# A change to a kernel

A Trainium2 kernel in raw Bass. Each change is traced through the code before it is run; then its result is given, and at the end why.

## The inputs

From the reference program:

~~~python
kernel_name = 'mk_dlrm_tower_d1_rec_r8_df1f7a'
~~~

The reference program's inputs, by name, type and shape:

~~~text
r_dense_t: float32 [2048, 256]
ids: int32 [2048, 26]
tbl_0: float32 [12500, 64]
tbl_1: float32 [1250, 64]
tbl_2: float32 [125000, 64]
tbl_3: float32 [1250, 64]
tbl_4: float32 [1000, 64]
tbl_5: float32 [12500, 64]
tbl_6: float32 [1000, 64]
tbl_7: float32 [12500, 64]
tbl_8: float32 [125000, 64]
tbl_9: float32 [1000, 64]
tbl_10: float32 [1250, 64]
tbl_11: float32 [1000, 64]
tbl_12: float32 [1250, 64]
tbl_13: float32 [1000, 64]
tbl_14: float32 [1000, 64]
tbl_15: float32 [12500, 64]
tbl_16: float32 [125000, 64]
tbl_17: float32 [12500, 64]
tbl_18: float32 [12500, 64]
tbl_19: float32 [1000, 64]
tbl_20: float32 [1000, 64]
tbl_21: float32 [12500, 64]
tbl_22: float32 [1000, 64]
tbl_23: float32 [1000, 64]
tbl_24: float32 [1000, 64]
tbl_25: float32 [12500, 64]
W_top1: float32 [768, 512]
b_top1: float32 [512]
W_top2: float32 [512, 256]
b_top2: float32 [256]
W_top3: float32 [256, 1]
L0_rec_Wd: float32 [128, 256]
L0_rec_gd: float32 [128]
L0_rec_bd: float32 [128]
L0_rec_Ws: float32 [128, 64]
L0_rec_gs: float32 [128]
L0_rec_bs: float32 [128]
L0_rec_Wsi: float32 [32, 26]
L0_rec_gsi: float32 [32]
L0_rec_bsi: float32 [32]
L0_rec_Wl: float32 [512, 528]
L0_rec_gl: float32 [512]
L0_rec_bl: float32 [512]
~~~

## The kernel

This version passes the check below. Parts that the changes do not touch are left out, as marked.

~~~python
import numpy as np
import concourse.bass as bass
from concourse import mybir
from contextlib import ExitStack
VOCABS = [12500, 1250, 125000, 1250, 1000, 12500, 1000, 12500, 125000, 1000, 1250, 1000, 1250,
          1000, 1000, 12500, 125000, 12500, 12500, 1000, 1000, 12500, 1000, 1000, 1000, 12500]
B, NS, D, E, P, KD = 2048, 26, 64, 128, 32, 256
OUT_LN, DIMS, H1, H2 = 512, 384, 512, 256
TB = 128
NT = B // TB
J = 4
G = TB // J
CH = 4
GC = G // CH
JN = J * NS
JP = J * P
W34 = P + 2
TW = J * W34
NPAIR = NS // 2
EPS = 1e-5
N_EXT = P + 2
K4 = N_EXT + P // 2
# ... lines 23 to 31 left out
def build(nc, ids, tables, dT, WdT, gd, bd, Ws, gs, bs, WsiT, gsi, bsi, WlT, glc, blc,
# ... lines 33 to 37 left out
    X = mybir.AxisListType.X
    ctx = ExitStack()
    with ctx:
        def sb(name, shape, dt=fp32):
            return ctx.enter_context(nc.sbuf_tensor(name, shape, dt))
# ... lines 43 to 46 left out
        ident = sb("ident", [128, 128])
        ones = sb("ones", [128, 128])
        avg = sb("avg", [128, 128])
        eps = sb("eps", [128, 2])
# ... lines 51 to 55 left out
        lhs0 = sb("lhs0", [128, E])
        lhs1 = sb("lhs1", [128, E])
        wsi4 = sb("wsi4", [JN, P])
        wsisum = sb("wsisum", [JN, 1])
        mixw = sb("mixw", [JN, J, P])
# ... lines 61 to 75 left out
        w1 = sb("w1", [128, 5, H1])
        w2 = sb("w2", [128, 4, H2])
        w3 = sb("w3", [128, 2])
        b1 = sb("b1", [128, 4])
        b2 = sb("b2", [128, 2])
        dt_all = sb("dt_all", [128, 2, B])
# ... lines 82 to 84 left out
        xrstd = sb("xrstd", [TB, NT])
        xr = sb("xr", [TB, 2, 4, E])
        x_all = sb("x_all", [E, B])
        sx_all = sb("sx_all", [TB, NT])
        idx_all = sb("idx_all", [TB, NT, NS], i32)
        idx = [sb(f"idx{v}", [TB, NS], i32) for v in range(2)]
        e_sb = [sb(f"e_sb{v}", [TB, NS * D]) for v in range(2)]
        eT = sb("eT", [128, NPAIR, TB])
        ege = sb("ege", [TB, NS, D])
# ... lines 94 to 100 stand in the diff
        sq = sb("sq", [E, 2, 512])
        ssq = sb("ssq", [E, 2, 16])
        sd2 = sb("sd2", [E, 2, 16])
        rstd2 = sb("rstd2", [E, 2, 16])
        T = sb("T", [E, G, TW])
        zs = [sb(f"zs{v}", [JP, G, W34]) for v in range(2)]
        zb = [sb(f"zb{v}", [TB, P, W34]) for v in range(2)]
        cz = sb("cz", [TB, 5 * 128])
        xt = sb("xt", [128, 5, TB])
# ... lines 110 to 114 left out
        hT = sb("hT", [128, 3, 2, TB])
        h1T = sb("h1T", [128, 4, 2 * TB])
        h2T = sb("h2T", [128, 2, 2 * TB])
        y_sb = sb("y_sb", [1, B])
        pA = ps("pA", [128, 2, 512])
        pM = ps("pM", [128, 512])
        pY = ps("pY", [128, 2, 512])
        pZ = ps("pZ", [128, 4, 256])
        pW = ps("pW", [128, 512])
# ... lines 124 to 131 left out
        late_dve = sem("late_dve")
# ... lines 133 to 143 left out
        sp_step = sem("sp_step")
# ... lines 145 to 147 left out
        gathered = [sem(f"gathered{v}") for v in range(2)]
# ... lines 149 to 151 left out
        ege_ready = sem("ege_ready")
        var1_ready = sem("var1_ready")
        sd1_ready = sem("sd1_ready")
        scaled = sem("scaled")
        es_stored = [sem(f"es_stored{v}") for v in range(2)]
        en_loaded = [sem(f"en_loaded{v}") for v in range(2)]
        mix_full = sem("mix_full")
        m_ready = sem("m_ready")
        y_full = sem("y_full")
# ... lines 161 to 164 left out
        t_ready = sem("t_ready")
        xcol_ready = sem("xcol_ready")
        z_full = sem("z_full")
# ... lines 168 to 170 left out
        zb_loaded = [sem(f"zb_loaded{v}") for v in range(2)]
        cz_dve = sem("cz_dve")
        cz_act = sem("cz_act")
        pair_full = sem("pair_full")
        xt_ready = sem("xt_ready")
# ... lines 176 to 181 left out
        hT_ready = sem("hT_ready")
        h1_full = sem("h1_full")
        h1_ready = sem("h1_ready")
        h2_full = sem("h2_full")
        h2_ready = sem("h2_ready")
        top_full = sem("top_full")
        y_ready = sem("y_ready")
        y_stored = sem("y_stored")
# ... lines 190 to 209 stand in the diff
            return bass.AP(tensor=base.tensor, offset=base.offset + size * W34, ap=[base.ap[0]] + free)
        early_dmas = [
            (ws[:, :], Ws), (vecs[:, 2:3], gs), (lhs0[D:D + 1, :], bs), (lhs1[0:1, :], bs),
            (wsi4[0:NS, :], WsiT), (wsi4[NS:2 * NS, :], WsiT), (wsi4[2 * NS:3 * NS, :], WsiT),
            (wsi4[3 * NS:4 * NS, :], WsiT),
        ]
        dense_dmas = [(wd[:, :, :], WdT.rearrange("(k p) e -> p k e", p=128)), (vecs[:, 0:1], gd), (vecs[:, 1:2], bd)]
        late_dmas = [
# ... lines 218 to 222 left out
            (w1[:, 0:3, :], W1[0:DIMS, :].rearrange("(k p) m -> p k m", p=128)),
            (w1[:, 3:5, :], W1[OUT_LN:OUT_LN + KD, :].rearrange("(k p) m -> p k m", p=128)),
            (w2[:, :, :], W2.rearrange("(k p) m -> p k m", p=128)),
            (w3[:, :], W3c), (b1[:, :], b1c), (b2[:, :], b2c),
        ]
        W_EARLY, W_DENSE, W_LATE = (16 * len(dmas) for dmas in (early_dmas, dense_dmas, late_dmas))
        XC = B // 512
        def x_bank(c):
# ... lines 231 to 236 stand in the diff
            sp.wait_ge(consts_ready, 1)
            for dst, src in early_dmas:
                sp.dma_start(dst, src).then_inc(w_early, 16)
            for dst, src in dense_dmas:
                sp.dma_start(dst, src).then_inc(w_dense, 16)
            for h in range(2):
                half = slice(B // 2 * h, B // 2 * (h + 1))
                sp.dma_start(dt_all[:, :, half], dT[:, half].rearrange("(k p) b -> p k b", p=128))\
                    .then_inc(dt_in[h], 16)
            for dst, src in late_dmas:
                sp.dma_start(dst, src).then_inc(w_late, 16)
            def tile(i, u):
                t = 2 * i + u
                v = 1 - u
                if exists(t - 1):
                    sp.wait_ge(zs_act, 32 * t)
                    sp.wait_ge(zs_dve, 32 * t)
                    sp.sem_inc(sp_step, 1)
                    sp.dma_start(z_dram[bass.ds(t - 1, 1)].rearrange("o g j p q -> (o j p) g q"),
                                 zs[v][:, :, :]).then_inc(zs_stored[v], 16)
                    sp.wait_ge(zs_stored[v], 16 * (i + u))
                    sp.sem_inc(sp_step, 1)
                    if later(t - 2):
                        sp.wait_ge(cz_dve, 7 * (t - 2))
                        sp.sem_inc(sp_step, 1)
                        sp.wait_ge(cz_act, 2 * (t - 2))
                    sp.sem_inc(sp_step, 1)
                    sp.dma_start(zb[v][:, :, :],
# ... lines 265 to 275 stand in the diff
                    sp.sem_inc(sp_step, 1)
                    sp.dma_start(en_sb[v][:, :, :],
                                 e_dram[bass.ds(t + 1, 1)].rearrange("o (g k) d -> (o k) g d", k=JN))\
                      .then_inc(en_loaded[v], 16)
            tiles(sp, tile)
            sp.wait_ge(y_ready, NT // 2)
            sp.dma_start(y_out.rearrange("b o -> o b"), y_sb[:, :]).then_inc(y_stored, 16)
            sp.wait_ge(y_stored, 16)
        @block.gpsimd
        def _(pool):
            nc.gpsimd.memset(ident[:, :], 0.0).then_inc(prep_pool, 1)
# ... lines 287 to 290 left out
            nc.gpsimd.affine_select(out=blockmask[:, :], in_=blockmask[:, :], compare_op=ALU.is_ge, fill=0.0,
                                    base=0, pattern=[[-NS, J]], channel_multiplier=1).then_inc(prep_pool, 1)
            pool.wait_ge(prep_pool, 4)
            nc.gpsimd.affine_select(out=blockmask[:, :], in_=blockmask[:, :], compare_op=ALU.is_ge, fill=0.0,
                                    base=NS - 1, pattern=[[NS, J]], channel_multiplier=-1).then_inc(prep_pool, 1)
            pool.wait_ge(ids_in, 16)
            def gather(i, v):
                t = 2 * i + v
                if later(16 * NS * i):
                    pool.wait_ge(gathered[v], 16 * NS * i)
# ... lines 301 to 308 stand in the diff
                        out=e_sb[v][:, n * D:(n + 1) * D], out_offset=None, in_=tables[n],
                        in_offset=bass.IndirectOffsetOnAxis(ap=idx[v][:, n:n + 1], axis=0))\
                        .then_inc(gathered[v], 16)
            gather(0, 0)
            gather(0, 1)
            with pool.Fori(1, NT // 2) as i:
# ... lines 315 to 317 left out
        def _(pe):
            mm = nc.tensor.matmul
# ... lines 320 to 322 left out
            mm(pW[:, 0:D], avg[:, :], ws[:, :], start=True, stop=True).then_inc(prep_pe, 1)
# ... lines 324 to 332 left out
            for c in range(XC + 2):
                if c < XC:
                    pe.wait_ge(dt_in[2 * c // XC], 16)
                    for a in range(4):
                        t = 4 * c + a
                        for k in range(2):
                            last = mm(x_bank(c)[:, E * a:E * (a + 1)], dt_all[:, k, TB * t:TB * (t + 1)], wd[:, k, :],
                                      start=(k == 0), stop=(k == 1))
                    last.then_inc(x_raw, 1)
                if c >= 2:
# ... lines 343 to 349 left out
                    last.then_inc(x_tr, 1)
            def late():
                pe.wait_ge(w_late, W_LATE)
                pe.wait_ge(late_dve, 1)
                pe.wait_ge(x_out, XC)
                for k in range(5):
                    for h in range(2):
                        last = mm(pM[:, 4 * k + 2 * h:4 * k + 2 * h + 2], selT_sb[:, h, 128 * k:128 * (k + 1)],
                                  gb[:, :], start=True, stop=True)
                last.then_inc(late_pe, 1)
                for t in range(NT):
                    last = mm(pW[:, t:t + 1], x_all[:, TB * t:TB * (t + 1)], ones[:, 0:1], start=True, stop=True)
                last.then_inc(late_pe, 1)
                pe.wait_ge(late_dve, 2)
                for k in range(5):
                    rows = 128 if k < 4 else K4
                    last = mm(pZ[0:K4, 0:2, :], dext[0:rows, k, :], wl[0:rows, k, :], start=(k == 0), stop=(k == 4))
                last.then_inc(late_pe, 1)
            def tile(i, u):
# ... lines 369 to 371 left out
                def z_fill(c, f):
                    tz, c1 = (t, c - 1) if c else (t - 1, CH - 1)
                    if not exists(tz):
                        return
                    if f == 0:
                        pe.wait_ge(t_ready, 8 * tz + 2 * c1 + 2)
                        pe.wait_ge(xcol_ready, 4 * tz + c1 + 1)
                    if later(32 * tz + 8 * c1 + 4 * f):
                        pe.wait_ge(zs_act, 32 * tz + 8 * c1 + 4 * f)
                        pe.wait_ge(zs_dve, 32 * tz + 8 * c1 + 4 * f)
                    for a in range(4):
# ... lines 383 to 404 stand in the diff
                        return
                    if q < 2:
                        pe.wait_ge(et_ready, 4 * s + q + 3)
                    else:
                        pe.wait_ge(ege_ready, 4 * s + q - 1)
                    for a in range(4 * q, min(4 * q + 4, NPAIR)):
# ... lines 411 to 440 stand in the diff
                    last.then_inc(out_full, 1)
                def z_transpose():
                    if not exists(t - 2):
                        return
                    pe.wait_ge(z_ready, t - 1)
                    for k in range(3):
# ... lines 447 to 537 stand in the diff
            def copy(out, in_, **k):
                return nc.scalar.activation(out, in_, ACT.Copy, **k)
            act.wait_ge(w_dense, W_DENSE)
            act.wait_ge(consts_ready, 2)
            for c in range(XC + 1):
                if c < XC:
# ... lines 544 to 549 left out
                    nc.scalar.activation(xsd[:, 4 * c:4 * c + 4], xss[:, 4 * c:4 * c + 4], ACT.Sqrt,
                                         bias=eps[:, 0:1], scale=1.0 / E).then_inc(x_sd, 1)
                if c >= 1:
                    act.wait_ge(x_tr, c)
                    nc.scalar.activation(x_all[:, 512 * (c - 1):512 * c], xt_bank(c - 1)[:, :], ACT.Identity,
                                         bias=vecs[:, 1:2], scale=vecs[:, 0:1]).then_inc(x_out, 1)
            def tile(i, u):
# ... lines 557 to 559 left out
                def z_copy(c, f):
                    tz, c1, w = (t, c - 1, u) if c else (t - 1, CH - 1, v)
                    if not exists(tz):
                        return
                    if c1 == 0 and f == 0 and later(16 * i):
                        act.wait_ge(zs_stored[w], 16 * i)
                    act.wait_ge(z_full, 8 * tz + 2 * c1 + f + 1)
                    g = GC * c1 + 4 * f
                    for j in range(2):
# ... lines 569 to 575 stand in the diff
                    if q == 0 and later(4 * s):
# ... lines 577 to 659 stand in the diff
        @block.vector
        def _(dve):
            V = nc.vector
            chain = [0]
# ... lines 664 to 669 left out
            V.memset(eps[:, 0:1], EPS).then_inc(consts_ready, 1)
# ... lines 671 to 686 left out
            V.tensor_scalar(wscg2[:, :, :], wsc2[:, :, :], vecs[:, 2:3], None, ALU.mult).then_inc(prep_dve, 1)
# ... lines 688 to 691 left out
            V.tensor_scalar(wd[:, 1, :], wd[:, 1, :], wdsum[:, 1:2], None, ALU.add).then_inc(prep_dve, 1)
# ... lines 693 to 707 left out
            for c in range(XC):
                dve.wait_ge(x_sq, c + 1)
                V.tensor_reduce(xss[:, 4 * c:4 * c + 4], xsq[:, c % 2, :, :], X, ALU.add).then_inc(x_ssq, 1)
# ... lines 711 to 720 left out
            def late():
# ... lines 722 to 738 left out
                ins.then_inc(late_dve, 1)
# ... lines 740 to 744 left out
                V.scalar_tensor_tensor(wlg[0:K4, 4, :], wl[0:K4, 4, :], pg[0:K4, 0, 4:5],
                                       pZ[0:K4, 0:2, :].rearrange("p a m -> p (a m)"), ALU.mult, ALU.add)\
                    .then_inc(late_dve, 1)
            def tile(i, u):
# ... lines 749 to 751 left out
                def z_copy(c, f):
                    tz, c1, w = (t, c - 1, u) if c else (t - 1, CH - 1, v)
                    if not exists(tz):
                        return
                    if c1 == 0 and f == 0 and later(16 * i):
                        dve.wait_ge(zs_stored[w], 16 * i)
                    dve.wait_ge(z_full, 8 * tz + 2 * c1 + f + 1)
                    g = GC * c1 + 4 * f
                    for j in range(2, 4):
                        quad = slice(P * j, P * (j + 1))
                        V.tensor_copy(zs[w][quad, g:g + 4, 0:P], pZ[quad, :, quad]).then_inc(zs_dve, 1)
                        V.tensor_copy(zs[w][quad, g:g + 4, P:W34], pZ[quad, :, JP + j:TW:J]).then_inc(zs_dve, 1)
                def ln1_product(q):
                    if not exists(s):
                        return
                    if q == 0:
                        dve.wait_ge(gathered[v], 16 * NS * (i + u + 1))
                    dve.wait_ge(gram_full, 4 * s + q + 1)
                    a, n = 512 * q, min(512, NS * D - 512 * q)
# ... lines 771 to 798 stand in the diff
                    V.tensor_copy(cz[:, 496:512], zb[v][:, 0:16, P]).then_inc(cz_dve, 1)
# ... lines 800 to 806 stand in the diff
                    V.bn_stats(bn6[:, :], pW[:, :]).then_inc(bn_ready, 1)
# ... lines 808 to 813 stand in the diff
                    if later(t - 1):
                        dve.wait_ge(zt_full, t - 1)
                    V.tensor_scalar(z_sb[:, :], pW[:, 0:DIMS], mv[:, 0:1], rstd3[:, 0:1], ALU.subtract, ALU.mult)\
                        .then_inc(z_ready, 1)
                for c in range(CH):
                    n = 4 * t + c
                    z_copy(c, 0)
                    if exists(t):
                        for h in range(2):
                            dve.wait_ge(sq_ready, 2 * n + h + 1)
# ... lines 824 to 831 stand in the diff
                        dve.wait_ge(rstd2_ready, n + 1)
                        if later(8 * t + 2 * c - 6):
                            dve.wait_ge(z_full, 8 * t + 2 * c - 6)
                        for h in range(2):
                            V.tensor_tensor(T[:, GC * c + h:GC * (c + 1):2, 0:JP].rearrange("e k (j p) -> e k j p", p=P),
# ... lines 837 to 851 stand in the diff
    from concourse.bass_utils import run_bass_kernel_spmd as run
    nc = bacc.Bacc("TRN2", target_bir_lowering=False, num_devices=1)
    blocks = pair_blocks()
# ... lines 855 to 889 left out
    e_dram = nc.dram_tensor("e_dram", (NT, TB * NS, D), mybir.dt.float32, kind="Internal").ap()
# ... lines 891 to 894 left out
~~~

## The check

Each version is built for the chip and then run in the instruction-level simulator with its race detector on. The run must end, and the outputs must be finite and agree with the reference within bounds. A version can fail by a data race, a semaphore race, a deadlock, NaN or inf, wrong values, a read of memory that it has not written, or a refusal by the build. The simulator fills memory that was never written with NaN and refuses most reads of bytes that still belong to an earlier tile. The race detector takes semaphore waits and drains, with what follows from them, as order. Queue order serves between TensorE's matmuls and transposes, except in the row-tile case below; on another engine it does not order a compute instruction's write after an earlier compute instruction's read, whatever the distance. It also counts as data races, when nothing orders them, two engines on one PSUM bank and 32-partition quadrant, reads included; two matmuls from different row tiles of one tiling mode into one bank and quadrant; and two Pool instructions in which different Q7 cores both read or both write the same 16 partitions, the cores being counted from each operand's start partition. A wait on an engine's compute instruction covers its earlier compute instructions. Most reads of SBUF or PSUM bytes last written under another tensor's name are refused, padding included.

## Change 1, to the kernel above

~~~diff
--- before.py
+++ after.py
@@ -94,7 +94,7 @@
         var1 = sb("var1", [TB, NS])
         sd1 = sb("sd1", [TB, NS])
         rstd1 = sb("rstd1", [TB, NS])
-        es_sb = [sb(f"es_sb{v}", [TB, NS * D]) for v in range(2)]
+        es_sb = [sb(f"es_sb{v}", [TB, NS, D]) for v in range(2)]
         en_sb = [sb(f"en_sb{v}", [JN, G, D]) for v in range(2)]
         m0 = [sb(f"m0_{v}", [128, 512]) for v in range(2)]
         m1 = [sb(f"m1_{v}", [128, 512]) for v in range(2)]
@@ -190,20 +190,24 @@
         block = ctx.enter_context(nc.Block())
         def exists(t):
             return not isinstance(t, int) or 0 <= t < NT
+        def is_tile(t, k):
+            return isinstance(t, int) and t == k
         def later(n):
             return not isinstance(n, int) or n > 0
         def tiles(eng, tile, late=None):
             tile(-1, 1)
             if late:
                 late()
-            tile(0, 0)
-            tile(0, 1)
-            with eng.Fori(1, NT // 2 - 1) as i:
+            for i in (0, 1):
+                tile(i, 0)
+                tile(i, 1)
+            with eng.Fori(2, NT // 2 - 1) as i:
                 tile(i, 0)
                 tile(i, 1)
             for i in (NT // 2 - 1, NT // 2):
                 tile(i, 0)
                 tile(i, 1)
+            tile(NT // 2 + 1, 0)
         def rects(v, size):
             base = zb[v][:, 0:1, 0:1]
             free = [[2 * size * (W34 + 1), P // (2 * size)]] + ([[W34, size], [1, size]] if size > 1 else [])
@@ -231,6 +235,8 @@
             return (pY if c < 2 else pA)[:, c % 2, :]
         def xt_bank(c):
             return pW if c % 2 else pM
+        def first_bank(m):
+            return (pW, pA[:, 1, :], pA[:, 0, :], pW)[m][:, 0:2 * TB]
         @block.sync
         def _(sp):
             sp.dma_start(idx_all[:, :, :], ids.rearrange("(t p) n -> p t n", p=TB)).then_inc(ids_in, 16)
@@ -265,11 +271,13 @@
                                  z_dram[bass.ds(t - 1, 1)].rearrange("o g j p q -> (o g j) p q"))\
                       .then_inc(zb_loaded[v], 16)
                 if exists(t + 1):
-                    sp.wait_ge(scaled, t + 2)
-                    sp.sem_inc(sp_step, 1)
-                    sp.dma_start(e_dram[bass.ds(t + 1, 1)].rearrange("o (b n) d -> (o b) (n d)", n=NS),
-                                 es_sb[v][:, :]).then_inc(es_stored[v], 16)
-                    sp.wait_ge(es_stored[v], 16 * (i + u + 1))
+                    for h in range(2):
+                        half = slice(NS // 2 * h, NS // 2 * (h + 1))
+                        sp.wait_ge(scaled, 2 * (t + 1) + h + 1)
+                        sp.sem_inc(sp_step, 1)
+                        sp.dma_start(e_dram[bass.ds(t + 1, 1)].rearrange("o (b n) d -> (o b) n d", n=NS)[:, half, :],
+                                     es_sb[v][:, half, :]).then_inc(es_stored[v], 16)
+                    sp.wait_ge(es_stored[v], 32 * (i + u + 1))
                     sp.sem_inc(sp_step, 1)
                     if later(4 * t):
                         sp.wait_ge(mix_full, 4 * t)
@@ -301,8 +309,8 @@
                 nc.gpsimd.tensor_copy(idx[v][:, :], idx_all[:, bass.ds(t, 1), :].rearrange("p o n -> p (o n)"))\
                   .then_inc(idx_ready, 1)
                 pool.wait_ge(idx_ready, t + 1)
-                if later(t - 1):
-                    pool.wait_ge(scaled, t - 1)
+                if later(2 * (t - 1)):
+                    pool.wait_ge(scaled, 2 * (t - 1))
                 pool.sem_inc(pool_step, 1)
                 for n in range(NS):
                     pool.indirect_dma_start(
@@ -383,22 +391,24 @@
                         g = GC * c1 + 4 * f + a
                         last = mm(pZ[:, a, 0:TW], T[:, g, 0:JP], T[:, g, :], start=True, stop=True)
                     last.then_inc(z_full, 1)
-                def ln1_transpose(q):
+                def ln1_transpose(s, w, si, q):
                     if not exists(s):
                         return
                     if q == 0:
-                        pe.wait_ge(gathered[v], 16 * NS * (i + u + 1))
+                        pe.wait_ge(gathered[w], 16 * NS * (si + 1))
                     if q < 2:
                         if later(4 * s):
                             pe.wait_ge(ege_ready, 4 * s)
                         else:
                             pe.wait_ge(x_scaled, XC)
                             pe.wait_ge(prep_dve, 4)
+                        if later(s - 2):
+                            pe.wait_ge(xt_ready, s - 2)
                     else:
                         pe.wait_ge(et_ready, 4 * s + q - 1)
                     for a in range(4 * q, min(4 * q + 4, NPAIR)):
                         last = nc.tensor.transpose(pA[:, q % 2, 128 * (a - 4 * q):128 * (a - 4 * q + 1)],
-                                                   e_sb[v][:, 128 * a:128 * (a + 1)], ident[:, :])
+                                                   e_sb[w][:, 128 * a:128 * (a + 1)], ident[:, :])
                     last.then_inc(tr_full, 1)
                 def ln1_gram(q):
                     if not exists(s):
@@ -411,30 +421,59 @@
                         last = mm(pA[:, q % 2, 128 * (a - 4 * q):128 * (a - 4 * q + 1)], eT[:, a, :], gram[:, :],
                                   start=True, stop=True)
                     last.then_inc(gram_full, 1)
-                def pairs_first():
+                def mix(t, n, c, w, ti):
+                    if not exists(t):
+                        return
+                    if c == 0:
+                        pe.wait_ge(en_loaded[w], 16 * (ti + 1))
+                        if not later(t):
+                            pe.wait_ge(late_dve, 3)
+                    if later(2 * n):
+                        pe.wait_ge(m_ready, 2 * n)
+                    for k in range(4):
+                        g = GC * c + 2 * k
+                        last = mm(pM[:, 128 * k:128 * (k + 1)], en_sb[w][:, g:g + 2, :],
+                                  mixw[:, :, :], start=True, stop=True)
+                    last.then_inc(mix_full, 1)
+                def project(c):
+                    if not exists(t):
+                        return
+                    n = 4 * t + c
+                    pe.wait_ge(m_ready, 2 * n + 2)
+                    for h in range(2):
+                        if later(2 * n + h - 1):
+                            pe.wait_ge(t_ready, 2 * n + h - 1)
+                        if h == 0:
+                            mm(pY[:, 0, :], lhs0[0:D + 1, :], m0[c % 2][0:D + 1, :], start=True, stop=True)\
+                                .then_inc(y_full, 1)
+                        else:
+                            mm(pY[:, 1, :], lhs1[:, :], m1[c % 2][:, :], start=True, stop=True)\
+                                .then_inc(y_full, 1)
+                def pairs():
                     if not exists(t - 1):
                         return
                     pe.wait_ge(cz_dve, 7 * t)
                     pe.wait_ge(cz_act, 2 * t)
+                    if exists(s):
+                        pe.wait_ge(ege_ready, 4 * (s + 1))
                     if u == 1 and exists(t - 3):
-                        pe.wait_ge(h2_ready, 2 * i)
-                    elif later(3 * (t - 1)):
-                        pe.wait_ge(hT_ready, 3 * (t - 1))
-                    for k in range(4):
-                        last = nc.tensor.transpose(pW[:, 128 * k:128 * (k + 1)], cz[:, 128 * k:128 * (k + 1)],
-                                                   ident[:, :])
+                        pe.wait_ge(h1_ready, 4 * (i - 1) + 3)
+                    if u == 0 and exists(t - 4):
+                        pe.wait_ge(h2_ready, 2 * (i - 1))
+                    for k in range(5):
+                        last = nc.tensor.transpose(pA[:, k // 4, 128 * (k % 4):128 * (k % 4 + 1)],
+                                                   cz[:, 128 * k:128 * (k + 1)], ident[:, :])
                     last.then_inc(pair_full, 1)
-                def pairs_second():
-                    if not exists(t - 1):
-                        return
-                    pe.wait_ge(xt_ready, 2 * t - 1)
-                    nc.tensor.transpose(pW[:, 0:128], cz[:, 512:640], ident[:, :]).then_inc(pair_full, 1)
                 def wl_product():
                     if not exists(t - 1):
                         return
-                    pe.wait_ge(xt_ready, 2 * t)
-                    if u == 1 and exists(t - 3):
-                        pe.wait_ge(y_ready, i)
+                    pe.wait_ge(xt_ready, t)
+                    if u == 1 and later(4 * i) and exists(t - 3):
+                        pe.wait_ge(h1_ready, 4 * i)
+                    elif u == 0 and exists(t - 4):
+                        pe.wait_ge(y_ready, i - 1)
+                    elif exists(t - 2):
+                        pe.wait_ge(hT_ready, 3 * (t - 1))
                     for k in range(5):
                         rows = 128 if k < 4 else K4
                         last = mm(pW[:, :], xt[0:rows, k, :], wlg[0:rows, k, :], start=(k == 0), stop=(k == 4))
@@ -447,91 +486,85 @@
                         last = nc.tensor.transpose(pW[:, 128 * k:128 * (k + 1)], z_sb[:, 128 * k:128 * (k + 1)],
                                                    ident[:, :])
                     last.then_inc(zt_full, 1)
-                def mlp_first(half):
+                def mlp_first(m):
                     if not (u == 1 and exists(t - 3)):
                         return
-                    if half == 0:
+                    if m == 0:
                         pe.wait_ge(hT_ready, 3 * (t - 1))
-                    else:
-                        pe.wait_ge(h1_ready, 4 * (i - 1) + 2)
-                    for a in range(2):
-                        m = 2 * half + a
-                        for k in range(5):
-                            rhs = hT[:, k, :, :] if k < 3 else dt_all[:, k - 3, bass.ds(TB * (t - 3), 2 * TB)]
-                            last = mm(pW[:, 256 * a:256 * (a + 1)], w1[:, k, 128 * m:128 * (m + 1)], rhs,
-                                      start=(k == 0), stop=(k == 4))
+                    elif m == 3:
+                        pe.wait_ge(h1_ready, 4 * (i - 1) + 1)
+                    elif exists(s):
+                        pe.wait_ge(ege_ready, 4 * (s + 1))
+                    for k in range(5):
+                        rhs = hT[:, k, :, :] if k < 3 else dt_all[:, k - 3, bass.ds(TB * (t - 3), 2 * TB)]
+                        last = mm(first_bank(m), w1[:, k, 128 * m:128 * (m + 1)], rhs,
+                                  start=(k == 0), stop=(k == 4))
                     last.then_inc(h1_full, 1)
-                def mlp_second():
-                    if not (u == 1 and exists(t - 3)):
-                        return
-                    pe.wait_ge(h1_ready, 4 * i)
-                    for m in range(2):
-                        for k in range(4):
-                            last = mm(pW[:, 256 * m:256 * (m + 1)], w2[:, k, 128 * m:128 * (m + 1)], h1T[:, k, :],
-                                      start=(k == 0), stop=(k == 3))
+                def mlp_second(m):
+                    if not (u == 0 and exists(t - 4)):
+                        return
+                    if m == 0:
+                        pe.wait_ge(h1_ready, 4 * (i - 1))
+                    if exists(s):
+                        pe.wait_ge(ege_ready, 4 * (s + 1))
+                    for k in range(4):
+                        last = mm(pA[:, m, 0:2 * TB], w2[:, k, 128 * m:128 * (m + 1)], h1T[:, k, :],
+                                  start=(k == 0), stop=(k == 3))
                     last.then_inc(h2_full, 1)
                 def mlp_third():
-                    if not (u == 1 and exists(t - 3)):
-                        return
-                    pe.wait_ge(h2_ready, 2 * i)
-                    if exists(t - 1):
-                        pe.wait_ge(xt_ready, 2 * t)
+                    if not (u == 0 and exists(t - 4)):
+                        return
+                    pe.wait_ge(h2_ready, 2 * (i - 1))
+                    if exists(t - 2):
+                        pe.wait_ge(hT_ready, 3 * (t - 1))
                     for k in range(2):
                         last = mm(pW[0:1, 0:256], w3[:, k:k + 1], h2T[:, k, :], start=(k == 0), stop=(k == 1))
                     last.then_inc(top_full, 1)
+                if is_tile(t, -1):
+                    for q in range(4):
+                        ln1_transpose(0, 0, 0, q)
+                if is_tile(t, 0):
+                    mix(0, 0, 0, 0, 0)
                 for c in range(CH):
                     n = 4 * t + c
+                    z_fill(c, 0)
                     if c == 0:
                         z_transpose()
-                    if c == 2:
-                        mlp_second()
-                    if c == 3:
-                        mlp_third()
-                    if exists(t):
-                        if c == 0:
-                            pe.wait_ge(en_loaded[u], 16 * (i + 1))
-                        if c == 0 and not later(t):
-                            pe.wait_ge(late_dve, 3)
-                        if later(2 * n):
-                            pe.wait_ge(m_ready, 2 * n)
-                        for k in range(4):
-                            g = GC * c + 2 * k
-                            last = mm(pM[:, 128 * k:128 * (k + 1)], en_sb[u][:, g:g + 2, :],
-                                      mixw[:, :, :], start=True, stop=True)
-                        last.then_inc(mix_full, 1)
-                    z_fill(c, 0)
-                    if exists(t):
-                        pe.wait_ge(m_ready, 2 * n + 2)
-                        for h in range(2):
-                            if later(2 * n + h - 1):
-                                pe.wait_ge(t_ready, 2 * n + h - 1)
-                            if h == 0:
-                                mm(pY[:, 0, :], lhs0[0:D + 1, :], m0[c % 2][0:D + 1, :], start=True, stop=True)\
-                                    .then_inc(y_full, 1)
-                            else:
-                                mm(pY[:, 1, :], lhs1[:, :], m1[c % 2][:, :], start=True, stop=True)\
-                                    .then_inc(y_full, 1)
+                    project(c)
                     if c == 0:
-                        ln1_transpose(0)
-                        ln1_transpose(1)
-                    if c == 1:
+                        if is_tile(t, 0):
+                            for q in range(4):
+                                ln1_transpose(1, 1, 0, q)
                         ln1_gram(0)
                         ln1_gram(1)
+                    if c == 1:
+                        mlp_first(0)
+                        mlp_second(0)
                     if c == 2:
-                        pairs_first()
+                        mlp_first(2)
+                        mlp_second(1)
                     if c == 3:
+                        if later(t + 1):
+                            ln1_transpose(t + 2, u, i + 1, 0)
+                            ln1_transpose(t + 2, u, i + 1, 1)
                         wl_product()
+                    if c < 3:
+                        mix(t, n + 1, c + 1, u, i)
+                    elif not is_tile(s, 0):
+                        mix(s, n + 1, 0, v, i + u)
                     z_fill(c, 1)
                     if c == 0:
-                        ln1_transpose(2)
-                        ln1_transpose(3)
-                        mlp_first(0)
-                    if c == 1:
                         ln1_gram(2)
                         ln1_gram(3)
+                    if c == 1:
                         mlp_first(1)
                     if c == 2:
-                        pairs_second()
+                        pairs()
+                        mlp_first(3)
+                        mlp_third()
+                    if c == 3 and later(t + 1):
+                        ln1_transpose(t + 2, u, i + 1, 2)
+                        ln1_transpose(t + 2, u, i + 1, 3)
             tiles(pe, tile, late)
         @block.scalar
         def _(act):
@@ -569,7 +602,7 @@
                         quad = slice(P * j, P * (j + 1))
                         copy(zs[w][quad, g:g + 4, 0:P], pZ[quad, :, quad]).then_inc(zs_act, 1)
                         copy(zs[w][quad, g:g + 4, P:W34], pZ[quad, :, JP + j:TW:J]).then_inc(zs_act, 1)
-                def ln1_copy(q):
+                def ln1_copy(s, q):
                     if not exists(s):
                         return
                     act.wait_ge(tr_full, 4 * s + q + 1)
@@ -577,83 +610,107 @@
                         act.wait_ge(gram_full, 4 * s)
                     a, n = 4 * q, min(4, NPAIR - 4 * q)
                     copy(eT[:, a:a + n, :], pA[:, q % 2, 0:128 * n]).then_inc(et_ready, 1)
+                def mixed(t, n, c):
+                    if not exists(t):
+                        return
+                    act.wait_ge(mix_full, n + 1)
+                    if later(2 * (n - 1)):
+                        act.wait_ge(y_full, 2 * (n - 1))
+                    copy(m0[c % 2][0:D, :], pM[0:D, :]).then_inc(m_ready, 1)
+                    copy(m1[c % 2][D:128, :], pM[D:128, :]).then_inc(m_ready, 1)
+                    if later(8 * t + 2 * c - 6):
+                        act.wait_ge(z_full, 8 * t + 2 * c - 6)
+                    copy(T[:, GC * c:GC * (c + 1), JP:JP + J],
+                         x_all[:, bass.ds(TB * t + 32 * c, 32)].rearrange("e (g j) -> e g j", j=J))\
+                        .then_inc(xcol_ready, 1)
+                def relu_first(m):
+                    if not (u == 1 and exists(t - 3)):
+                        return
+                    act.wait_ge(h1_full, 4 * (i - 1) + m + 1)
+                    if m == 0 and later(2 * (i - 1)):
+                        act.wait_ge(h2_full, 2 * (i - 1))
+                    nc.scalar.activation(h1T[:, m, :], first_bank(m), ACT.Relu,
+                                         bias=b1[:, m:m + 1]).then_inc(h1_ready, 1)
+                def relu_second(m):
+                    if not (u == 0 and exists(t - 4)):
+                        return
+                    act.wait_ge(h2_full, 2 * (i - 2) + m + 1)
+                    if m == 0 and later(i - 2):
+                        act.wait_ge(top_full, i - 2)
+                    nc.scalar.activation(h2T[:, m, :], pA[:, m, 0:2 * TB], ACT.Relu,
+                                         bias=b2[:, m:m + 1]).then_inc(h2_ready, 1)
+                if is_tile(t, -1):
+                    for q in range(4):
+                        ln1_copy(0, q)
+                if is_tile(t, 0):
+                    mixed(0, 0, 0)
                 for c in range(CH):
                     n = 4 * t + c
+                    z_copy(c, 0)
                     if c == 0 and exists(t - 2):
                         act.wait_ge(zt_full, t - 1)
-                        if later(2 * (i - 1)):
-                            act.wait_ge(h1_full, 2 * (i - 1))
+                        if later(4 * (i - 1)):
+                            act.wait_ge(h1_full, 4 * (i - 1))
                         for k in range(3):
                             nc.scalar.activation(hT[:, k, u, :], pW[:, 128 * k:128 * (k + 1)], ACT.Identity,
                                                  bias=bl_sb[:, k:k + 1], scale=gl_sb[:, k:k + 1]).then_inc(hT_ready, 1)
-                    if c == 2 and exists(t - 1):
-                        act.wait_ge(zb_loaded[v], 16 * (i + u))
-                        if later(2 * (t - 1)):
-                            act.wait_ge(pair_full, 2 * (t - 1))
-                        copy(cz[:, 0:256].rearrange("b (r c) -> b r c", c=16), zb[v][:, 16:32, 0:16]).then_inc(cz_act, 1)
-                        copy(cz[:, 256:384].rearrange("b (s r c) -> b s r c", r=8, c=8), rects(v, 8)).then_inc(cz_act, 1)
-                    if c == 2 and u == 1 and exists(t - 3):
-                        act.wait_ge(h2_full, i)
-                        if later(i - 1):
-                            act.wait_ge(top_full, i - 1)
-                        for m in range(2):
-                            nc.scalar.activation(h2T[:, m, :], pW[:, 256 * m:256 * (m + 1)], ACT.Relu,
-                                                 bias=b2[:, m:m + 1]).then_inc(h2_ready, 1)
-                    if c == 3 and u == 1 and exists(t - 3):
-                        act.wait_ge(top_full, i)
-                        copy(y_sb[:, bass.ds(TB * (t - 3), 2 * TB)], pW[0:1, 0:256]).then_inc(y_ready, 1)
-                    if exists(t):
-                        act.wait_ge(mix_full, n + 1)
-                        if later(2 * (n - 1)):
-                            act.wait_ge(y_full, 2 * (n - 1))
-                        copy(m0[c % 2][0:D, :], pM[0:D, :]).then_inc(m_ready, 1)
-                        copy(m1[c % 2][D:128, :], pM[D:128, :]).then_inc(m_ready, 1)
-                        if later(8 * t + 2 * c - 6):
-                            act.wait_ge(z_full, 8 * t + 2 * c - 6)
-                        copy(T[:, GC * c:GC * (c + 1), JP:JP + J],
-                             x_all[:, bass.ds(TB * t + 32 * c, 32)].rearrange("e (g j) -> e g j", j=J))\
-                            .then_inc(xcol_ready, 1)
-                    z_copy(c, 0)
                     if exists(t):
                         for h in range(2):
                             act.wait_ge(y_full, 2 * n + h + 1)
                             if later(2 * n + h - 1):
                                 act.wait_ge(ssq_ready, 2 * n + h - 1)
                             nc.scalar.activation(sq[:, h, :], pY[:, h, :], ACT.Square).then_inc(sq_ready, 1)
-                    if c == 0:
-                        ln1_copy(0)
-                        ln1_copy(1)
                     if exists(t):
                         act.wait_ge(ssq_ready, 2 * n + 2)
                         if later(n):
                             act.wait_ge(rstd2_ready, n)
                         nc.scalar.activation(sd2[:, :, :], ssq[:, :, :], ACT.Sqrt, bias=eps[:, 1:2]).then_inc(sd2_ready, 1)
+                    if c == 0 and is_tile(t, 0):
+                        for q in range(4):
+                            ln1_copy(1, q)
+                    if c == 1:
+                        if exists(s):
+                            act.wait_ge(var1_ready, 4 * s + 3)
+                            nc.scalar.activation(sd1[:, :], var1[:, :], ACT.Sqrt, bias=eps[:, 0:1])\
+                                .then_inc(sd1_ready, 1)
+                        relu_first(0)
+                        relu_second(0)
+                    if c == 2:
+                        relu_first(2)
+                        relu_second(1)
+                    if c == 3 and later(t + 1):
+                        ln1_copy(t + 2, 0)
+                        ln1_copy(t + 2, 1)
+                    if c < 3:
+                        mixed(t, n + 1, c + 1)
+                    elif not is_tile(s, 0):
+                        mixed(s, n + 1, 0)
+                    if c == 2 and exists(t - 1):
+                        act.wait_ge(zb_loaded[v], 16 * (i + u))
+                        if later(t - 1):
+                            act.wait_ge(pair_full, t - 1)
+                        copy(cz[:, 0:256].rearrange("b (r c) -> b r c", c=16), zb[v][:, 16:32, 0:16]).then_inc(cz_act, 1)
+                        copy(cz[:, 256:384].rearrange("b (s r c) -> b s r c", r=8, c=8), rects(v, 8)).then_inc(cz_act, 1)
                     if c == 3 and exists(t - 1):
                         act.wait_ge(ln3_ready, 2 * t - 1)
                         nc.scalar.activation(sd3[:, :], mv[:, 1:2], ACT.Sqrt, bias=eps[:, 0:1]).then_inc(sd3_ready, 1)
+                    z_copy(c, 1)
+                    if c == 1:
+                        relu_first(1)
                     if c == 2 and exists(t - 1):
-                        act.wait_ge(pair_full, 2 * t - 1)
+                        act.wait_ge(pair_full, t)
                         if later(t - 1):
                             act.wait_ge(out_full, t - 1)
-                        copy(xt[:, 0:4, :], pW[:, :]).then_inc(xt_ready, 1)
-                    z_copy(c, 1)
-                    if c == 0:
-                        ln1_copy(2)
-                        ln1_copy(3)
-                    if c == 2 and exists(t - 1):
-                        act.wait_ge(pair_full, 2 * t)
-                        copy(xt[0:K4, 4, :], pW[0:K4, 0:128]).then_inc(xt_ready, 1)
-                    if c < 2 and u == 1 and exists(t - 3):
-                        act.wait_ge(h1_full, 2 * (i - 1) + c + 1)
-                        if c == 0 and later(i - 1):
-                            act.wait_ge(h2_full, i - 1)
-                        for a in range(2):
-                            m = 2 * c + a
-                            nc.scalar.activation(h1T[:, m, :], pW[:, 256 * a:256 * (a + 1)], ACT.Relu,
-                                                 bias=b1[:, m:m + 1]).then_inc(h1_ready, 1)
-                    if c == 1 and exists(s):
-                        act.wait_ge(var1_ready, 3 * s + 2)
-                        nc.scalar.activation(sd1[:, :], var1[:, :], ACT.Sqrt, bias=eps[:, 0:1]).then_inc(sd1_ready, 1)
+                        copy(xt[:, :, :].rearrange("p k b -> p (k b)"),
+                             pA[:, :, :].rearrange("p h b -> p (h b)")[:, 0:5 * TB]).then_inc(xt_ready, 1)
+                    if c == 2:
+                        relu_first(3)
+                    if c == 2 and u == 0 and exists(t - 4):
+                        act.wait_ge(top_full, i - 1)
+                        copy(y_sb[:, bass.ds(TB * (t - 4), 2 * TB)], pW[0:1, 0:256]).then_inc(y_ready, 1)
+                    if c == 3 and later(t + 1):
+                        ln1_copy(t + 2, 2)
+                        ln1_copy(t + 2, 3)
             def late():
                 act.wait_ge(w_late, W_LATE)
             tiles(act, tile, late)
@@ -771,28 +828,37 @@
                     flat = ege[:, :, :].rearrange("b n d -> b (n d)")
                     V.tensor_tensor(flat[:, a:a + n], pA[:, q % 2, 0:n], e_sb[v][:, a:a + n], ALU.mult)\
                         .then_inc(ege_ready, 1)
-                def ln1_finish():
+                def ln1_sum(h):
                     if not exists(s):
                         return
+                    half = slice(NS // 2 * h, NS // 2 * (h + 1))
                     dve.wait_ge(ege_ready, 4 * s + 4)
-                    V.tensor_reduce(var1[:, :], ege[:, :, :], X, ALU.add).then_inc(var1_ready, 1)
-                    dve.wait_ge(var1_ready, 3 * s + 1)
+                    V.tensor_reduce(var1[:, half], ege[:, half, :], X, ALU.add).then_inc(var1_ready, 1)
+                def ln1_guard():
+                    if not exists(s):
+                        return
+                    dve.wait_ge(var1_ready, 4 * s + 2)
                     V.tensor_scalar(var1[:, :], var1[:, :], 0.0, None, ALU.max).then_inc(var1_ready, 1)
-                    compact()
+                def ln1_scale():
+                    if not exists(s):
+                        return
                     dve.wait_ge(sd1_ready, s + 1)
                     V.reciprocal(rstd1[:, :], sd1[:, :]).then_inc(var1_ready, 1)
-                    dve.wait_ge(var1_ready, 3 * s + 3)
-                    if later(16 * (i + u)):
-                        dve.wait_ge(es_stored[v], 16 * (i + u))
-                    V.tensor_tensor(es_sb[v][:, :].rearrange("b (n d) -> b n d", d=D),
-                                    e_sb[v][:, :].rearrange("b (n d) -> b n d", d=D),
-                                    rstd1[:, :].unsqueeze(2).to_broadcast([TB, NS, D]), ALU.mult).then_inc(scaled, 1)
+                    dve.wait_ge(var1_ready, 4 * s + 4)
+                    if later(32 * (i + u)):
+                        dve.wait_ge(es_stored[v], 32 * (i + u))
+                    for h in range(2):
+                        half = slice(NS // 2 * h, NS // 2 * (h + 1))
+                        V.tensor_tensor(es_sb[v][:, half, :],
+                                        e_sb[v][:, :].rearrange("b (n d) -> b n d", d=D)[:, half, :],
+                                        rstd1[:, half].unsqueeze(2).to_broadcast([TB, NS // 2, D]), ALU.mult)\
+                            .then_inc(scaled, 1)
                 def compact():
                     if not exists(t - 1):
                         return
                     dve.wait_ge(zb_loaded[v], 16 * (i + u))
-                    if later(2 * (t - 1)):
-                        dve.wait_ge(pair_full, 2 * (t - 1))
+                    if later(t - 1):
+                        dve.wait_ge(pair_full, t - 1)
                     V.tensor_copy(cz[:, 384:448].rearrange("b (s r c) -> b s r c", r=4, c=4), rects(v, 4)).then_inc(cz_dve, 1)
                     V.tensor_copy(cz[:, 448:480].rearrange("b (s r c) -> b s r c", r=2, c=2), rects(v, 2)).then_inc(cz_dve, 1)
                     V.tensor_copy(cz[:, 480:496], rects(v, 1)).then_inc(cz_dve, 1)
@@ -800,7 +866,7 @@
                     V.tensor_copy(cz[:, 512 + N_EXT:512 + K4], zb[v][:, 16:32, P]).then_inc(cz_dve, 1)
                     V.tensor_copy(cz[:, 512:512 + P], zb[v][:, :, P + 1]).then_inc(cz_dve, 1)
                     V.tensor_copy(cz[:, 512 + P:512 + P + 1], sx_all[:, bass.ds(t - 1, 1)]).then_inc(cz_dve, 1)
-                def ln3():
+                def ln3_statistics():
                     if not exists(t - 1):
                         return
                     dve.wait_ge(out_full, t)
@@ -808,6 +874,9 @@
                     dve.wait_ge(bn_ready, t)
                     dve.sem_inc(dve_step, 1)
                     V.bn_aggr(mv[:, :], bn6[:, :]).then_inc(ln3_ready, 1)
+                def ln3_rows():
+                    if not exists(t - 1):
+                        return
                     dve.wait_ge(sd3_ready, t)
                     V.reciprocal(rstd3[:, :], sd3[:, :]).then_inc(ln3_ready, 1)
                     dve.wait_ge(ln3_ready, 2 * t)
@@ -824,8 +893,8 @@
                             V.tensor_reduce(ssq[:, h, :], sq[:, h, :].rearrange("e (b p) -> e b p", p=P), X, ALU.add)\
                                 .then_inc(ssq_ready, 1)
                     if c == 1:
-                        ln1_product(0)
-                        ln1_product(1)
+                        ln1_sum(1)
+                        ln1_guard()
                     if exists(t):
                         dve.wait_ge(sd2_ready, n + 1)
                         V.reciprocal(rstd2[:, :, :], sd2[:, :, :]).then_inc(rstd2_ready, 1)
@@ -837,15 +906,22 @@
                                             pY[:, h, :].rearrange("e (k j p) -> e k j p", j=J, p=P),
                                             rstd2[:, h, :].rearrange("e (k j) -> e k j", j=J).unsqueeze(3)
                                             .to_broadcast([E, 4, J, P]), ALU.mult).then_inc(t_ready, 1)
+                    if c == 0:
+                        ln1_product(0)
+                        ln1_product(1)
+                    if c == 2:
+                        compact()
                     if c == 3:
-                        ln3()
+                        ln3_statistics()
                     z_copy(c, 1)
-                    if c == 1:
+                    if c == 0:
                         ln1_product(2)
                         ln1_product(3)
-                        ln1_finish()
-                        if not exists(s):
-                            compact()
+                        ln1_sum(0)
+                    if c == 1:
+                        ln1_scale()
+                    if c == 3:
+                        ln3_rows()
             tiles(dve, tile, late)
 def kernel(**inputs):
     import concourse.bacc as bacc
~~~

### Trace

1. Hunks in order.
- `es_sb` becomes [TB, NS, D], same bytes.
- `tiles`: i = 0, 1 static, `Fori(2, 7)`, i = 7, 8 static, new `tile(9, 0)` (t = 18); `is_tile` added.
- `first_bank(m)`: pW, pA bank 1, pA bank 0, pW, columns 0:256.
- SP: store in halves, `scaled` 2 and `es_stored` 32 per tile. Pool waits `scaled >= 2*(t-1)`.
- PE: `ln1_transpose` runs for tile t+2 at c = 3, new `xt_ready` wait; `mix` one chunk ahead; `pairs` writes pA banks 0 and 1; `mlp_first` per m; `mlp_second` writes pA one tile later.
- ACT: matching reorder; one `xt` copy from pA[0:640].
- DVE: `ln1_finish` and `ln3` split, `var1_ready` 4 per tile.

2. The lines defining t, s, v are left out; the unchanged wait `gathered[v] >= 16*NS*(i+u+1)` and `4*s+q` fit t = 2i+u, s = t+1, v = 1-u.

3. Prologue counts. At t = -1: transposes q = 0..3 of tile 0 give `tr_full` 4; ACT copies all four first; grams for s = 0 at c = 0; `later(0)` skips c = 3. At t = 0, c = 0: transposes of tile 1 wait `ege_ready >= 4`, which DVE gave at t = -1; grams s = 1 follow. At c = 3 of t = 0: tile 2, `gathered[0] >= 16*26*2`. Pool's gather t = 2 needs `scaled >= 2`, given at t = -1, c = 1. No cycle there. PE t = 0: `mix(0,0,0)` needs `en_loaded[0] >= 16`, SP's t = -1 load after `scaled` 1, 2 and `es_stored[0] >= 32`. Satisfied.

4. `mix(s, n+1, 0, v, i+u)` at c = 3 waits `en_loaded[v] >= 16*(i+u+1)`. SP's tile t load needs `scaled` 2t+4 (DVE c = 1 of t) and `mix_full >= 4t`, reached at c = 2 of t-1 (n+1 = 4t-1 gives count 4t). Before it SP waits `zs_act >= 32t`, reached at c = 0 of t, and `cz_dve >= 7(t-2)`, long past. ACT's `mixed` for n+1 = 4t+c+1 waits `z_full >= 8t+2c-4`, given two chunks earlier. The counts agree.

5. pA, transposes at c = 3 of tile t (parameter s' = t+2). Earlier readers of pA in tile t: DVE products, covered by `ege_ready >= 4s'` = 4(t+2); the `xt` copy of tile t, the t-th increment, covered by `xt_ready >= s'-2` = t. ACT's `relu_first(1)`, `(2)` and `relu_second(0)`, `(1)` precede that copy on ACT, and a wait covers earlier instructions. At t = 0 no copy exists and `later(0)` skips. The last transposes are at t = 13, where `pairs` exists.

6. pA, grams at c = 0 of t+1: q = 0 writes bank 0, waits `et_ready >= 4s+3`, the copy q = 2 from bank 0; q = 1 waits 4s+4. q = 2 waits `ege_ready >= 4s+1`. DVE's product q waits `gram_full`, after those copies. `eT` rewrite q = 0 waits `gram_full >= 4s'`. Banks are exclusive.

7. pA, MLP writes. u = 1: `mlp_first(1)` (bank 1) and `(2)` (bank 0) wait `ege_ready >= 4(s+1)`. When s does not exist (t = 15, 17): at t = 15 the last pA readers are tile 14's `xt` copy and `relu_second`; `wl_product` at t = 14 waited `xt_ready >= 14`. At t = 17 the copy of t = 16 is covered alike. `pairs` at u = 1 waits `h1_ready >= 4(i-1)+3`; ACT's order is m = 0, 1, 2, 3, so the third is m = 2, covering both banks. At u = 0 it waits `h2_ready >= 2(i-1)`: i = 2 gives 2, both relus. `mlp_second(0)` at t = 18 follows `h1_ready >= 32`, which comes after relu m = 1, 2. Does ACT reach `relu_first(2)` before the `cz` copies that `pairs` needs? Yes, and PE issues `mlp_first(2)` before `pairs`; no cycle.

8. pW, u = 1. `z_transpose` waits `z_ready >= t-1`, the `ln3_rows` read of tile t-1's pW. `mlp_first(0)` waits `hT_ready >= 3(t-1)`: t = 3 gives 6 (tiles 2, 3). `mlp_first(3)` waits relu m = 0. `wl_product` waits `h1_ready >= 4i`, relu m = 3. At t = 1 no branch applies; pW was last read by `late`, covered by `late_dve >= 3` provided the left-out DVE lines read it earlier. At t = 2: `hT_ready >= 3`.

9. pW, u = 0, t >= 4. `mlp_third` waits hT copies; `wl_product` waits `y_ready >= i-1` (i = 2 gives 1), the copy after the hT reads on ACT. t = 17: `z_transpose` waits `z_ready >= 16`; m = 3 is read by relu, and at t = 18 `mlp_third` waits `h2_ready >= 16`, later on ACT. `y_ready` ends at 8 = NT//2. DVE `bn_stats` waits `out_full >= t`, after all ACT reads of pW; ACT's next hT reads wait `zt_full`.

10. SBUF write-after-read. hT slot 0 at t = 2i waits `h1_full >= 4(i-1)`: t = 4 gives 4, all of t = 3. Slot 1 at t = 5 likewise. `h1T` at i waits `h2_full >= 2(i-1)`: t = 5 gives 2, from t = 4. `h2T` waits `top_full >= i-2`. `cz` waits `pair_full >= t-1`; `xt` waits `out_full >= t-1`. All counts match one increment per tile.

11. ln1 on DVE. `ln1_sum(0)` of s writes `var1`, read by ACT's sqrt of s-1, covered by DVE's `sd1_ready >= s`. The sqrt waits 4s+3, the guard. It writes `sd1`, read by the reciprocal of s-1 (count 4s), covered by the same wait. `rstd1` rewrite against the earlier scale reads: `sd1_ready` follows from the guard, a later DVE instruction. `ege` rewrite against the sums of s-1: DVE waited `var1_ready >= 4(s-1)+4`. `e_sb` regather waits both halves of tile t-2, which follow its grams and transposes.

12. Semaphore `es_stored[v]`: two DMAs, waited only at the full 32; next pair is issued after SP's own wait. `scaled` comes from one engine. `mv` and `sd3`: `bn_aggr` of t follows `out_full`; DVE waited `sd3_ready` and `ln3_ready` of t-1, but the `tensor_scalar` reading `mv` increments `z_ready`, which PE waits in `z_transpose` before `wl_product`; at t = 1 there is no earlier read.

13. The `xt` copy reads 640 fp32 across two pA banks; all five 128×128 transposes write them under pA. `cz[:, 512+K4:640]` has no printed writer; its initialisation may be in left-out lines, and the old second transpose read the same range. Rows K4.. of slot 4 are never read by `wl_product`. The Trainium skill, page Advanced Engine Details and Errata, states that trn2 can read several PSUM banks in one instruction. Dynamic i starts at 2, so `exists` true in the loop holds for t-4 >= 0 and t+2 <= 15.

14. c = 3 cycle test: PE transposes q = 0, 1, `wl_product`, `mix`, `z_fill`, q = 2, 3; ACT copies 0, 1, `mixed`, `sd3` (needs `out_full` via DVE), `z_copy`, copies 2, 3. Each wait points backward.

15. No unordered access or cycle was found. The riskiest new access is the c = 3 transpose into pA after the `xt` copy, closed by `pe.wait_ge(xt_ready, s - 2)`. A pass is expected.

Verdict before the run: it passes the check (chance of passing: 77 in 100).

### Result

The version passed the check.

## Why change 1 passed

A near version failed with a data race:

~~~text
PsumBankConflict: PSUM bank conflict (core 0): Activation READ(pW) and the earlier PE WRITE(pW) both use PSUM bank 7, partitions 0-31, and nothing orders them: the earlier instruction is PE instruction #440 and engine Activation is only synchronized with PE instructions through #428.
Prior Instruction I-1367 :  PE Matmult out=[dt.float32@pW_set+256:[[512, 128], [1, 256]]] in=[dt.float32@dt_all_set:[[4096, 128], [1, 256]], dt.float32@w1_set+1664:[[2560, 128], [1, 128]]] start_tensor_calc=False stop_tensor_calc=False tile_size=(128, 128) tile_position=(0, 0) 
[cut]
~~~

From that version to this one (the hunks that bear on the fault; 4 others are left out):

~~~diff
--- before.py
+++ after.py
@@ -236,4 +236,6 @@
         def xt_bank(c):
             return pW if c % 2 else pM
+        def first_bank(m):
+            return (pW, pA[:, 1, :], pA[:, 0, :], pW)[m][:, 0:2 * TB]
         @block.sync
         def _(sp):
@@ -486,9 +492,11 @@
                     if m == 0:
                         pe.wait_ge(hT_ready, 3 * (t - 1))
-                    elif m >= 2:
-                        pe.wait_ge(h1_ready, 4 * (i - 1) + m - 1)
+                    elif m == 3:
+                        pe.wait_ge(h1_ready, 4 * (i - 1) + 1)
+                    elif exists(s):
+                        pe.wait_ge(ege_ready, 4 * (s + 1))
                     for k in range(5):
                         rhs = hT[:, k, :, :] if k < 3 else dt_all[:, k - 3, bass.ds(TB * (t - 3), 2 * TB)]
-                        last = mm(pW[:, 256 * (m % 2):256 * (m % 2 + 1)], w1[:, k, 128 * m:128 * (m + 1)], rhs,
+                        last = mm(first_bank(m), w1[:, k, 128 * m:128 * (m + 1)], rhs,
                                   start=(k == 0), stop=(k == 4))
                     last.then_inc(h1_full, 1)
@@ -620,5 +630,5 @@
                     if m == 0 and later(2 * (i - 1)):
                         act.wait_ge(h2_full, 2 * (i - 1))
-                    nc.scalar.activation(h1T[:, m, :], pW[:, 256 * (m % 2):256 * (m % 2 + 1)], ACT.Relu,
+                    nc.scalar.activation(h1T[:, m, :], first_bank(m), ACT.Relu,
                                          bias=b1[:, m:m + 1]).then_inc(h1_ready, 1)
                 def relu_second(m):
~~~

The weak place was `mlp_first`, now one 256-column group per m with its own `h1_full` increment. The deciding rule is in the message and in the Trainium skill, page "PSUM — Partial Sum Buffer": two engines on one bank and quadrant collide even at disjoint columns. `pW` is [128, 512] fp32, one bank.

The near version wrote `pW[:, 256 * (m % 2):256 * (m % 2 + 1)]` with no wait for m = 1. The message's matmul writes `pW_set+256` with `w1_set+1664`, which is 3·512 + 128: k = 3, m = 1. The message is cut before it prints the Activation read, but the waits identify it as `relu_first(0)` on columns 0:256, which waits only for the `h1_full` increment of m = 0. The `hT` reads of `pW` end before `mlp_first(0)` through `hT_ready`, and `relu_first(1)` waits for m = 1. The gap from #428 to #440 is 12 instructions, which fits the order printed above: 4 of `mix`, 4 of `z_fill` and k = 0 to 3 of m = 1. The original kernel also used both halves of `pW`, but wrote them before one increment and waited for `h1_ready >= 4 * (i - 1) + 2` before reuse.

Here `first_bank(m)` sends m = 1 and m = 2 to `pA` banks 1 and 0, behind `pe.wait_ge(ege_ready, 4 * (s + 1))` where s exists. Only m = 3 returns to `pW`, after `pe.wait_ge(h1_ready, 4 * (i - 1) + 1)`, the relu of m = 0. The pass is a simulator result; the chip was not run.

The trace in hindsight. The forecast was right. Steps 7 and 8 decided it: m = 1, 2 in `pA`, m = 3 behind the relu of m = 0. Step 15 ranked the `xt_ready` wait as the riskiest place; the near version broke at `mlp_first`.

Step 10 is false in "All counts match one increment per tile": `h1_full` takes 4, `h2_full` 2 and `top_full` 1 per pair of tiles; `pair_full` and `out_full` take 1 per tile. The waits quoted there recount correctly.

Step 2 (t, s, v), step 8 (`pW` at t = 1) and step 13 (the writer of `cz[:, 512+K4:640]`) rested on left-out lines; the pass settles them for the simulator.

To carry over. When one matmul group with a single completion increment is split into groups that signal separately, check for each group whether the next one writes the PSUM bank that the reader is still reading. Disjoint columns of one bank do not separate two engines; another bank or a wait on the reader does.
